# A change to a kernel

A Trainium2 kernel in raw Bass. Each change is traced through the code before it is run; then its result is given, and at the end why.

## The inputs

From the reference program:

~~~python
kernel_name = 'mk_rec_standalone_d1_rec_r8_3a40f9'
~~~

The reference program's inputs, by name, type and shape:

~~~text
r_items: int32 [1024, 50]
r_alias_inputs: int32 [1024, 50]
L0_rec_item_emb: float32 [37501, 128]
L0_rec_adj_values: float32 [450000]
L0_rec_Wq: float32 [128, 128]
L0_rec_bq: float32 [128]
L0_rec_Wk: float32 [128, 128]
L0_rec_bk: float32 [128]
L0_rec_Wv: float32 [128, 128]
L0_rec_bv: float32 [128]
L0_rec_inputs: int32 [256, 50]
L0_rec_adj_indices: int32 [2, 450000]
~~~

## The kernel

This version passes the check below. Parts that the changes do not touch are left out, as marked.

~~~python
import struct
from contextlib import ExitStack
import concourse.bass as bass
from concourse import mybir
F32 = mybir.dt.float32
BF16 = mybir.dt.bfloat16
I32 = mybir.dt.int32
ALU = mybir.AluOpType
ACT = mybir.ActivationFunctionType
AX = mybir.AxisListType
P = 128
N_NODES = 37501
# ... lines 13 to 19 left out
BIN_NODES = 256
BINS = -(-N_NODES // BIN_NODES)
BLOCKS = BINS * BIN_NODES // P
# ... lines 23 to 27 left out
EDGE_COLS = -(-N_EDGES // P)
SETS = 2
PLANES = 3
SORT_COLS = 2048
COLUMN_BITS = 11
PHASES = 18
BLOCK_BITS = 7
TURN_BLOCKS = SORT_COLS // P
BANK_BLOCKS = 4
TURN_BANKS = TURN_BLOCKS // BANK_BLOCKS
# ... lines 38 to 43 stand in the diff
BODY_TILES = BODY_GROUPS * QUARTER
HALF_TILES = 2 * QUARTER
PAD_TILES = -(-BINS * (P - 1) // P)
SET_TILES = ((SORT_COLS - 1) // BODY_TILES * BODY_TILES,)
SET_COLS = (SET_TILES[0] - PAD_TILES, EDGE_COLS - SET_TILES[0] + PAD_TILES)
SET_AT = (0, SET_COLS[0])
SET_TILES += (SET_COLS[1] + PAD_TILES,)
SET_BODIES = tuple(x // BODY_TILES for x in SET_TILES)
BODIES = sum(SET_BODIES)
# ... lines 53 to 58 left out
HIGHS = (BINS - 1) // 16 + 1
# ... lines 60 to 62 left out
COUNT_GROUPS = tuple(-(-x // (COUNT_CHUNKS * COUNT_COLS)) for x in SET_COLS)
COUNT_CHUNK = tuple(x * COUNT_COLS for x in COUNT_GROUPS)
HALF_AT = (0, COUNT_CHUNKS * COUNT_CHUNK[0])
HALF_COLS = COUNT_CHUNKS * sum(COUNT_CHUNK)
EMB_BLOCKS = 3
EMB_TURNS = BLOCKS // EMB_BLOCKS
NORM_BLOCKS = 7
NORM_CHUNKS = BLOCKS // NORM_BLOCKS
SESSION_GROUPS = SESSIONS // P
PART = 10
# ... lines 73 to 84 left out
assert all(x + BINS <= SORT_COLS and y % BODY_TILES == 0 and y <= SORT_COLS for x, y in zip(SET_COLS, SET_TILES))
assert NORM_CHUNKS * NORM_BLOCKS == BLOCKS and NORM_CHUNKS % 2 == 0
assert SCORE_TAIL <= SCORE_COLS and HIGHS * COUNT_COLS <= P
def stage_of(k, j):
    return k * (k - 1) // 2 + k - 1 - j
def turns_before(k, j):
    return 0 if k <= COLUMN_BITS else 2 * (k - COLUMN_BITS) - 1 + (k < PHASES and j < COLUMN_BITS)
def column_bit(j):
    return j - COLUMN_BITS if j >= COLUMN_BITS else j
def before_turn(k, j):
    return COLUMN_BITS <= k < PHASES and (j == 0 or (k > COLUMN_BITS and j == COLUMN_BITS))
# ... lines 96 to 101 stand in the diff
def partners(keys, j, mirrored):
    halves = keys.rearrange("p (b two h) -> p b two h", two=2, h=2 ** j)
    return halves[:, :, 0, :], halves[:, :, 1, ::-1] if mirrored else halves[:, :, 1, :]
def partners_by_direction(keys, j, y):
    parts = keys.rearrange("p (b way c two h) -> p b way c two h", way=2, c=2 ** (y - j - 1), two=2, h=2 ** j)
    return [(parts[:, :, way, :, 0, :], parts[:, :, way, :, 1, :]) for way in range(2)]
# ... lines 108 to 113 left out
def held(engine, value):
    return value if isinstance(value, int) else engine.to_reg(value)
def wait_past(engine, semaphore, value):
    if not (isinstance(value, int) and value <= 0):
        engine.wait_ge(semaphore, value)
def bass_graph_session_scores(
    nc, emb, edge_src, edge_dst, edge_val, items, alias, wq_t, bq, wk, bk, wv_t, bv, scores
):
    sorted_v = nc.dram_tensor("sorted_edges", [P, PLANES, TILES], I32, kind="Internal").ap()
    places_v = nc.dram_tensor("tile_places", [1, TILES], I32, kind="Internal").ap()
# ... lines 124 to 129 left out
    with ctx:
        def sb(name, shape, dt):
            return ctx.enter_context(nc.sbuf_tensor(name, shape, dt))
        def sem(name):
            return ctx.enter_context(nc.semaphore(name))
        table = sb("table", [P, TABLE_WORDS], F32)
        table_b = table[:, :].rearrange("p (j d) -> p j d", d=DIM)
        S = SESSION_GROUPS * LENGTH
        room = sb("room", [P, 12288 + PART * DIM + S + 4 * LENGTH], F32)
        work, side, patterns = room[:, 0:8192], room[:, 8192:12288], room[:, 12288:12288 + PART * DIM]
        def in_table(at, cols, dt=F32):
            return table[:, at:at + cols].bitcast(dt)
        def in_room(at, cols, dt=F32):
            return room[:, at:at + cols].bitcast(dt)
        rows = work[:, 0:2048].rearrange("p (s d) -> p s d", d=DIM)
        places = work[:, 2048:4096].rearrange("p (s n) -> p s n", n=BIN_NODES)
        C = SORT_COLS
        keys = [[in_table(0, C), in_table(C, C)], [in_room(4096, C), in_room(4096 + 2 * C, C)]]
        vals = [[in_table(2 * C, C), in_table(3 * C, C)], [in_room(4096 + C, C), in_room(4096 + 3 * C, C)]]
        swap = [[in_table(4 * C, C // 2, I32), in_table(4 * C + C // 2, C // 2, I32)], [in_room(4096 + 4 * C, C // 2, I32)]]
# ... lines 150 to 157 left out
        near_int = [plane(keys[z][1 - last_keys], z) for z in range(SETS)]
        near_plane = [plane(work[:, 2048:4096], 0, F32), near_int[1].bitcast(F32)]
        place_plane = [plane(work[:, 0:2048], 0)[0:1], plane(room[:, 12288:], 1)[0:1]]
        place_step = [plane(table[:, 4 * C:5 * C], 0)[0:1], plane(keys[1][1 - last_keys], 1)[0:1]]
# ... lines 162 to 165 left out
        at = 5 * C
        src, dst, val, dst_ok, key_high = (
            in_table(at + k * EDGE_COLS, EDGE_COLS, F32 if k == 2 else I32) for k in range(5))
        at += 5 * EDGE_COLS
        halves = in_table(at, HALF_COLS, BF16)
        high, low = halves[:, 0:HALF_COLS], halves[:, HALF_COLS:2 * HALF_COLS]
# ... lines 172 to 177 left out
        high_i, low_i = in_room(4096, EDGE_COLS, I32), in_table(0, EDGE_COLS, I32)
# ... lines 179 to 189 left out
        row_i = patterns[:, 0:256].bitcast(I32)
        zeros_b = patterns[:, 256:320].bitcast(BF16)
        bin_key_i, bin_key, filled = (patterns[:, 320:320 + BINS].bitcast(I32), patterns[:, 320:320 + BINS],
                                      patterns[:, 480:480 + BINS].bitcast(I32))
        col8_i = patterns[:, 640:768].bitcast(I32)
        same_col = patterns[:, 768:896]
        FILLERS = SORT_COLS - min(SET_COLS)
        filler_i = in_room(12288 + 896, FILLERS, I32)
        prod = patterns[:, :].rearrange("p (l d) -> p l d", d=DIM)
        picked_i = room[:, 12288 + PART * DIM:12288 + PART * DIM + S + 2 * LENGTH].bitcast(I32)
        row_f = sb("row_f", [P, BIN_NODES], F32)[:, :]
        no_f = sb("no_f", [P, 1], F32)
        part_i = sb("part_i", [P, 1], I32)
        part_f = sb("part_f", [P, 1], F32)
        part_x = sb("part_x", [P, 2], I32)
        part_xf = sb("part_xf", [P, 2], F32)
# ... lines 206 to 211 stand in the diff
        wq_sb = sb("wq_sb", [DIM, DIM], F32)
        wk_sb = sb("wk_sb", [DIM, DIM + 1], F32)
        wv_sb = sb("wv_sb", [DIM, DIM], F32)
        bq_sb = sb("bq_sb", [DIM, 1], F32)
        bv_sb = sb("bv_sb", [1, DIM], F32)
        spread, counts_masked, missing, bin_step, scratch = (
            work[:, 2560 + k * 192:2560 + k * 192 + n]
            for k, n in enumerate((HIGHS * LOWS, LOWS * COUNT_COLS, BINS, BINS, LOWS * COUNT_COLS)))
        missing_i, bin_step_i = missing.bitcast(I32), bin_step.bitcast(I32)
        folded_counts = counts_masked[:, 0:LOWS]
        edges = [sb(f"edges{h}", [P, PLANES * HALF_TILES], I32) for h in range(4)]
        tile_place = [sb(f"tile_place{h}", [1, HALF_TILES], I32) for h in range(4)]
        items_f, alias_f, picked, match = (
            work[:, 4096 + k * S:4096 + (k + 1) * S] for k in range(4))
        items_i, alias_i = (work[:, 4096 + k * S:4096 + (k + 1) * S].bitcast(I32) for k in range(4, 6))
        at = 12288 + PART * DIM + S + 2 * LENGTH
        group_items = [room[:, at + k * LENGTH:at + (k + 1) * LENGTH].bitcast(I32) for k in range(2)]
# ... lines 229 to 234 left out
        tiny = sb("tiny", [P, 8], F32)
        tiles_done = sb("tiles_done", [1, len(PIECES) - 1], F32)
        turns_done = sb("turns_done", [1, len(PIECES) - 1], I32)
        banks = ctx.enter_context(nc.psum_tensor("banks", [P, 8, 512], F32))
# ... lines 239 to 241 left out
        uppers_ps, marks_ps = turned_ps[:, 0:C // 2], turned_ps[:, C // 2:C].bitcast(I32)
        def product_ps(q, k):
            return banks[:, 2 * (q % 2) + k // 2, 256 * (k % 2):256 * (k % 2) + 256]
        def pair(k):
            return banks[:, 2 * k:2 * k + 2, :].rearrange("p b n -> p (b n)")
# ... lines 247 to 262 left out
        vals_split = [sem(f"vals_split{z}") for z in range(SETS)]
        sort_step = [sem(f"sort_step{z}") for z in range(SETS)]
        compared = [sem(f"compared{z}") for z in range(SETS)]
        swapped = [sem(f"swapped{z}") for z in range(SETS)]
        vals_copied = [sem(f"vals_copied{z}") for z in range(SETS)]
# ... lines 268 to 273 stand in the diff
        near_split = [sem(f"near_split{z}") for z in range(SETS)]
        place_step_made = [sem(f"place_step_made{z}") for z in range(SETS)]
        places_made = [sem(f"places_made{z}") for z in range(SETS)]
        near_turned = [sem(f"near_turned{z}") for z in range(SETS)]
        vals_taken = [sem(f"vals_taken{z}") for z in range(SETS)]
# ... lines 279 to 324 left out
        select_placed = sem("select_placed")
        scored = [sem(f"scored{k}") for k in range(SCORE_SLOTS)]
        taken = [sem(f"taken{k}") for k in range(SCORE_SLOTS)]
        stored = [sem(f"stored{k}") for k in range(SCORE_SLOTS)]
        def piece_of(y, k):
# ... lines 330 to 336 stand in the diff
        ZERO_CHUNKS = -(-(TABLE_WORDS - 5 * C) // ZERO_WORDS)
        ZERO_STAGE = 24
        def uses_before(k, g, i):
            return g * (SCORE_TURNS + (k == 0)) + i
        def all_groups(engine, scores_of):
            @each_turn(engine, (SESSION_GROUPS - 2) // 2)
            def _(i):
# ... lines 344 to 349 left out
        def _(sp):
            for z in range(SETS):
                cols = slice(SET_AT[z], SET_AT[z] + SET_COLS[z])
                sp.dma_start(dst[:, cols], edge_dst[:, cols]).then_inc(dst_loaded[z], 16)
# ... lines 354 to 384 left out
            def _(i):
# ... lines 386 to 395 left out
            def _(g):
                @each_turn(sp, SCORE_TURNS)
                def _(i):
# ... lines 399 to 408 left out
        def _(pool):
            pool.iota(row_i, [[1, BIN_NODES]], base=0, channel_multiplier=0).then_inc(patterns_made, 1)
            pool.iota(part_i[:, :], [[0, 1]], base=0, channel_multiplier=1).then_inc(patterns_made, 1)
            pool.iota(col8_i, [[0, LOWS], [1, COUNT_COLS]], base=0, channel_multiplier=0).then_inc(patterns_made, 1)
            pool.iota(filler_i, [[1, FILLERS]], base=0, channel_multiplier=N_NODES // P - 4).then_inc(patterns_made, 1)
            def gather_rows(y, source):
                @each_turn(pool, BODIES)
                def _(i):
# ... lines 417 to 434 left out
            def _(i):
# ... lines 436 to 449 left out
        def _(pe):
            pe.wait_ge(constants_made, 1)
            HC, LC = HIGHS * COUNT_COLS, LOWS * COUNT_COLS
            for z in range(SETS):
                pe.matmul(counts_ps[z], zeros_b[:, 0:HC], zeros_b[:, 0:LC], start=True, stop=False, skip_group_check=True)
                G = COUNT_GROUPS[z]
                for c in range(COUNT_CHUNKS):
# ... lines 457 to 459 left out
                    for x in range(G):
                        last = pe.matmul(counts_ps[z], highs[:, x::G], lows[:, x::G], start=False, stop=False,
                                         skip_group_check=True)
                    last.then_inc(counted, 1)
                pe.matmul(counts_ps[z], zeros_b[:, 0:HC], zeros_b[:, 0:LC], start=False, stop=True,
                          skip_group_check=True).then_inc(counts_done, 1)
# ... lines 466 to 468 left out
            def turn_keys(z, x, k, j, first_k, first_j):
                if x:
                    pe.wait_ge(swapped[z], halves_done(z, first_k, first_j))
                source = keys[z][(stage_of(k, j) + x + 1) % 2]
                for b in range(TURN_BANKS):
                    pe.wait_ge(compared[z], halves_done(z, k, j) - (z == 0 and b < TURN_BANKS // 2))
                    for m in range(BANK_BLOCKS):
                        cols = slice((b * BANK_BLOCKS + m) * P, (b * BANK_BLOCKS + m + 1) * P)
                        last = pe.transpose(turned_ps[:, cols], source[:, cols], ident[:, :])
                    last.then_inc(keys_turned[z], 1)
            def turn_vals(z, x, k, j):
                source = vals[z][(stage_of(k, j) + 1) % 2]
                for b in range(TURN_BANKS):
                    pe.wait_ge(swapped[z], halves_done(z, k, j) - (z == 0 and b < TURN_BANKS // 2))
                    pe.wait_ge(keys_placed[z], x * TURN_BANKS + b + 1)
                    for m in range(BANK_BLOCKS):
                        cols = slice((b * BANK_BLOCKS + m) * P, (b * BANK_BLOCKS + m + 1) * P)
                        last = pe.transpose(turned_ps[:, cols], source[:, cols], ident[:, :])
                    last.then_inc(vals_turned[z], 1)
            def turn(z, x, k, j, first_k, first_j):
                yield group_of(k, j, 2) + 2
                turn_keys(z, x, k, j, first_k, first_j)
                yield group_of(k, j, 4) + 2
                turn_vals(z, x, k, j)
            def turns(z):
                for k in range(COLUMN_BITS + 1, PHASES + 1):
                    x = 2 * (k - COLUMN_BITS - 1)
                    yield from turn(z, x, k - 1, 0, k - 1, COLUMN_BITS - 1)
                    if k < PHASES:
                        yield from turn(z, x + 1, k, COLUMN_BITS, k, k - 1)
            def multiply(y, i, q):
                pe.wait_ge(gathered[y][q % 4], i * (32 * QUARTER) + (q // 4 + 1) * (16 * QUARTER))
                pe.wait_ge(weights_made[y][q % 4], i * 2 + (q // 4 + 1))
                wait_past(pe, folded[y][(q + 2) % 4], i * 2 + ((q - 2) // 4 + 1))
                for t in range(QUARTER):
                    for h in range(2):
                        last = pe.matmul(
                            product_ps(q, t)[:, h * DIM:(h + 1) * DIM],
# ... lines 507 to 514 stand in the diff
                for q in range(BODY_GROUPS):
                    multiply(0, i, q)
                    while due == i * BODY_GROUPS + q:
                        due = next(turning, None)
            assert due is None
            with pe.Fori(SET_BODIES[0], BODIES) as i:
# ... lines 521 to 523 left out
            def _(i):
# ... lines 525 to 528 left out
            def _(i):
                for k in range(2):
                    pe.wait_ge(normalized[k], i + 1)
                    wait_past(pe, g_placed[k], i)
                    for j in range(NORM_BLOCKS):
                        last = pe.transpose(banks[:, 2 * k + j // 4, (j % 4) * P:(j % 4 + 1) * P],
                                            normed[k][:, j, :], ident[:, :])
                    last.then_inc(g_turned[k], 1)
# ... lines 537 to 539 left out
            def turn_sum(g):
                pe.wait_ge(sess_summed, g + 1)
                pe.transpose(sess_t_ps, sess_sum, ident[:, :]).then_inc(sess_turned, 1)
# ... lines 543 to 548 left out
            def mix(g, parity, parts):
                for x in parts:
                    pe.wait_ge(seq_weighted, g * PARTS + x + 1)
                    for l in range(PART // 2):
                        last = pe.matmul(mix_ps, seq_part(parity, x)[:, l, :], ident[:, :], start=(x == 0 and l == 0),
                                         stop=(x == PARTS - 1 and l == PART // 2 - 1))
                    last.then_inc(seq_mixed, 1)
# ... lines 556 to 559 left out
            def turn_select(g):
                pe.wait_ge(selected, g + 1)
                pe.transpose(select_ps, select, ident[:, :]).then_inc(select_turned, 1)
            def score(k, g, parity, i, col, width):
                wait_past(pe, taken[k], uses_before(k, g, i))
                for h in range(-(-width // 512)):
                    w = min(512, width - 512 * h)
                    last = pe.matmul(banks[:, 2 * k + h, 0:w], select_t[parity],
                                     table[:, bass.ds(col + 512 * h, w)], start=True, stop=True)
                last.then_inc(scored[k], 1)
            def slot(k, g, parity, i):
                score(k, g, parity, i, i * TURN_COLS + k * SCORE_COLS, SCORE_COLS)
            def scores_of(g, parity, more):
                pe.wait_ge(select_placed, g + 1)
                @each_turn(pe, MEET)
                def _(i):
# ... lines 576 to 609 left out
        def _(act):
            for z in range(SETS):
                cols = slice(SET_AT[z], SET_AT[z] + SET_COLS[z])
                halves_of = slice(HALF_AT[z], HALF_AT[z] + SET_COLS[z])
                act.wait_ge(numbers_split, 2 * z + 1)
                act.copy(high[:, halves_of], high_i[:, cols]).then_inc(numbers_turned, 1)
                act.wait_ge(numbers_split, 2 * z + 2)
                act.copy(low[:, halves_of], low_i[:, cols]).then_inc(numbers_turned, 1)
            def copy_vals(z, k, j):
                s = stage_of(k, j)
                if s:
                    act.wait_ge(swapped[z], halves_done(z, k, j + 1) if j < k - 1 else halves_done(z, k - 1, 0))
                act.copy(vals[z][(s + 1) % 2], vals[z][s % 2]).then_inc(vals_copied[z], 1)
            def place_keys(z, x, s, bit, turned_to_tiles):
                into = keys[z][(s + x) % 2]
                for b in range(TURN_BANKS):
                    act.wait_ge(keys_turned[z], x * TURN_BANKS + b + 1)
                    cols = slice(b * 512, b * 512 + 512)
                    if turned_to_tiles:
# ... lines 629 to 631 left out
                        act.activation(to[:, :, 1, :], taken_from[:, :, 1, :], ACT.Copy, scale=-1.0
                                       ).then_inc(keys_placed[z], 1)
                    else:
                        act.activation(into[:, cols], turned_ps[:, cols], ACT.Copy, scale=way[:, bit:bit + 1]
                                       ).then_inc(keys_placed[z], 1)
            def place_vals(z, x, s):
                for b in range(TURN_BANKS):
                    act.wait_ge(vals_turned[z], x * TURN_BANKS + b + 1)
                    last = act.copy(vals[z][(s + 1 - z) % 2][:, b * 512:b * 512 + 512],
                                    turned_ps[:, b * 512:b * 512 + 512])
                last.then_inc(vals_placed if z else vals_copied[z], 1)
            def copy_uppers(k, j):
                s, x = stage_of(k, j), turns_before(k, j)
                bit = column_bit(j)
                if s:
                    act.wait_ge(compared[1], s)
                uppers = keys[1][(s + x) % 2].rearrange("p (b two h) -> p b two h", two=2, h=2 ** bit)[:, :, 1, :]
                act.copy(uppers_ps.rearrange("p (b h) -> p b h", h=2 ** bit), uppers).then_inc(uppers_copied, 1)
# ... lines 650 to 653 left out
            def sort_vals(z):
                act.wait_ge(vals_split[z], 1)
                for k in range(1, PHASES + 1):
                    for j in range(k - 1, -1 if k < PHASES else BLOCK_BITS - 1, -1):
# ... lines 658 to 666 left out
                        if z:
                            if turns_before(k, j):
                                act.wait_ge(vals_placed, turns_before(k, j))
                                act.wait_ge(keys_placed[1], turns_before(k, j) * TURN_BANKS)
# ... lines 671 to 675 left out
            def save_records(z):
# ... lines 677 to 684 left out
                act.wait_ge(swapped[z], halves_done(z, PHASES, BLOCK_BITS))
# ... lines 686 to 691 left out
                act.dma_start(places_v[:, at:at + SET_TILES[z]], place_plane[z]).then_inc(heads_saved[z], 16)
# ... lines 693 to 704 left out
            def store_pieces(y, stored_in, stored):
                for k, turns in enumerate(turns_of):
                    act.wait_ge(folded[y][3], turns)
                    blocks = piece_of(y, k)
                    act.dma_start(stored_in[:, blocks, :], table_b[:, blocks, :]).then_inc(stored, 16)
# ... lines 710 to 719 left out
            def _(i):
                for k in range(2):
                    wait_past(act, summed[k], i)
                    blocks = bass.ds(i * (2 * NORM_BLOCKS) + k * NORM_BLOCKS, NORM_BLOCKS)
                    act.activation(squares[k], table_b[:, blocks, :], ACT.Square).then_inc(squared[k], 1)
# ... lines 725 to 729 left out
            def _(i):
                for k in range(2):
                    act.wait_ge(g_turned[k], i + 1)
                    at = i * (2 * NORM_BLOCKS * P) + k * NORM_BLOCKS * P
                    act.copy(table[:, bass.ds(at, NW)], pair(k)[:, 0:NW]).then_inc(g_placed[k], 1)
# ... lines 735 to 747 left out
            def take(k, g, i, width):
                act.wait_ge(scored[k], uses_before(k, g, i) + 1)
                wait_past(act, stored[k], uses_before(k, g, i) * 16)
                act.copy(out_stage[k][:, 0:width], pair(k)[:, 0:width]).then_inc(taken[k], 1)
            def scores_of(g, parity, more):
                @each_turn(act, MEET)
                def _(i):
# ... lines 755 to 777 left out
        def _(dve):
            steps = [0]
            def done(instruction):
                steps[0] += 1
                instruction.then_inc(dve_step, 1)
                dve.wait_ge(dve_step, steps[0])
            dve.memset(zeros_b, 0.0).then_inc(constants_made, 1)
            done(dve.memset(no_f[:, :], 0.0))
            done(dve.memset(ones_f[:, :], 1.0))
            dve.wait_ge(patterns_made, 4)
# ... lines 788 to 799 stand in the diff
            done(dve.tensor_scalar(part_x[:, 0:1], part_i[:, :], COUNT_COLS - 1, None, ALU.bitwise_and))
            done(dve.tensor_scalar(part_x[:, 1:2], part_i[:, :], 3, None, ALU.logical_shift_right))
            done(dve.tensor_copy(part_xf[:, :], part_x[:, :]))
            done(dve.tensor_copy(col8_f, col8_i))
            done(dve.tensor_scalar(same_col, col8_f, part_xf[:, 0:1], None, ALU.is_equal))
            done(dve.tensor_scalar(same_high[:, :], row_f[:, 0:HIGHS], part_xf[:, 1:2], None, ALU.is_equal))
            for z in range(SETS):
                pads = slice(HALF_AT[z] + SET_COLS[z], HALF_AT[z] + COUNT_CHUNKS * COUNT_CHUNK[z])
                if pads.start < pads.stop:
                    done(dve.memset(high[:, pads], 255.0))
                    done(dve.memset(low[:, pads], 0.0))
            def split_numbers(z):
                cols = slice(SET_AT[z], SET_AT[z] + SET_COLS[z])
                dve.wait_ge(dst_loaded[z], 16)
                done(dve.tensor_scalar(dst_ok[:, cols], dst[:, cols], 0.0, float(N_NODES - 1), ALU.max, ALU.min))
                dve.tensor_scalar(high_i[:, cols], dst_ok[:, cols], 12, None, ALU.logical_shift_right
                                  ).then_inc(numbers_split, 1)
                dve.tensor_scalar(low_i[:, cols], dst_ok[:, cols], 8, LOWS - 1, ALU.logical_shift_right,
                                  ALU.bitwise_and).then_inc(numbers_split, 1)
            def highs_lows(z, c):
                n, w = z * COUNT_CHUNKS + c, COUNT_CHUNK[z]
                cols = slice(HALF_AT[z] + c * w, HALF_AT[z] + (c + 1) * w)
# ... lines 822 to 824 left out
                for h in range(HIGHS):
                    dve.tensor_scalar(is_high[n % 2][:, h * w:(h + 1) * w], high[:, cols], float(h), None, ALU.is_equal)
                for l in range(LOWS):
                    last = dve.tensor_scalar(is_low[n % 2][:, l * w:(l + 1) * w], low[:, cols], float(l), None,
                                             ALU.is_equal)
                last.then_inc(highs_lows_made, 1)
            def clean_sources(z):
                cols = slice(SET_AT[z], SET_AT[z] + SET_COLS[z])
                dve.wait_ge(edges_loaded, 32)
                done(dve.tensor_scalar(key_high[:, cols], src[:, cols], 0.0, float(N_NODES), ALU.is_lt, ALU.mult))
                done(dve.tensor_tensor(src[:, cols], src[:, cols], key_high[:, cols], ALU.add))
                done(dve.tensor_scalar(src[:, cols], src[:, cols], 0.0, float(N_NODES - 1), ALU.max, ALU.min))
            def make_vals(z):
                cols = slice(SET_AT[z], SET_AT[z] + SET_COLS[z])
                done(dve.tensor_tensor(key_high[:, cols], dst_ok[:, cols], dst[:, cols], ALU.is_equal))
                dve.wait_ge(numbers_turned, 2 * SETS)
                done(dve.tensor_tensor(vals[z][0][:, 0:SET_COLS[z]], val[:, cols], key_high[:, cols], ALU.mult))
                dve.memset(vals[z][0][:, SET_COLS[z]:SORT_COLS], 0.0).then_inc(vals_split[z], 1)
                dve.wait_ge(vals_split[z], 1)
            def make_keys(z):
# ... lines 845 to 851 stand in the diff
                                       ALU.bitwise_or))
                done(dve.tensor_scalar(keys[z][0][:, SET_COLS[z]:SORT_COLS], filler_i[:, 0:SORT_COLS - SET_COLS[z]],
                                       LAST_KEY, None, ALU.add))
            HC = HIGHS * COUNT_COLS
            def fill_bins(z):
                dve.wait_ge(counts_done, z + 1)
                done(dve.tensor_tensor(scratch[0:HC, :], counts_ps[z], same_col[0:HC, :], ALU.mult))
                done(dve.tensor_reduce(folded_counts[0:HC, :], scratch[0:HC, :].rearrange(
                    "p (l c) -> p l c", l=LOWS), AX.X, ALU.add))
                dve.tensor_tensor(spread[0:HC, :].rearrange("p (h l) -> p h l", h=HIGHS),
                                  same_high[0:HC, :, None].to_broadcast([HC, HIGHS, LOWS]),
                                  folded_counts[0:HC, None, :].to_broadcast([HC, HIGHS, LOWS]),
                                  ALU.mult).then_inc(spread_made, 1)
                dve.wait_ge(counts_spread, z + 1)
                done(dve.tensor_copy(missing_i, all_counts_ps[z][:, 0:BINS]))
                done(dve.tensor_scalar(missing_i, missing_i, P - 1, None, ALU.bitwise_and))
                done(dve.tensor_scalar(missing_i, missing_i, -1.0, float(P), ALU.mult, ALU.add))
                done(dve.tensor_scalar(missing_i, missing_i, P - 1, None, ALU.bitwise_and))
                done(dve.tensor_copy(missing, missing_i))
                done(dve.tensor_scalar(filled, missing, part_f[:, 0:1], None, ALU.is_gt))
                done(dve.copy_predicated(keys[z][0][:, SET_COLS[z]:SET_COLS[z] + BINS], filled, bin_key))
                done(dve.tensor_scalar(keys[z][0], keys[z][0], way[:, 0:1], None, ALU.mult))
# ... lines 874 to 878 left out
            highs_lows(0, 2)
            make_vals(0)
            make_keys(0)
            highs_lows(0, 3)
            clean_sources(1)
# ... lines 884 to 913 stand in the diff
                marks = [all_marks[:, p * width // 2:(p + 1) * width // 2] for p in range(parts)]
                for part, m in zip(cols, marks):
                    if one_way:
                        pairs = [(*partners(kin[:, part], bit, mirrored), *partners(kout[:, part], bit, mirrored),
                                  m.rearrange("p (b h) -> p b h", h=2 ** bit))]
                    else:
                        m = m.rearrange("p (b way c h) -> p b way c h", way=2, c=2 ** (y - bit - 1), h=2 ** bit)
                        pairs = [(*of, *into, m[:, :, w]) for w, (of, into) in enumerate(zip(
                            partners_by_direction(kin[:, part], bit, y), partners_by_direction(kout[:, part], bit, y)))]
                    if z and one_way:
                        uppers = uppers_ps.rearrange("p (b h) -> p b h", h=2 ** bit)
                        pairs = [(a, uppers[:, :, ::-1] if mirrored else uppers, *more) for a, b, *more in pairs]
# ... lines 926 to 944 stand in the diff
                        h = 2 ** bit
                        into, of = (x.rearrange("p (b two h) -> p b two h", two=2, h=h) for x in (into, of))
                        m = m.rearrange("p (b h) -> p b h", h=h)[:, :, None, :].to_broadcast([P, width // 2 // h, 2, h])
                        if h == 1:
                            into, m, of = into[:, :, :, 0], m[:, :, :, 0], of[:, :, ::-1, 0]
                        else:
                            of = of[:, :, ::-1, :]
                        dve.copy_predicated(into, m, of).then_inc(swapped[z], 1)
                        yield
                        yield
                        continue
                    if one_way:
                        pairs = [(*partners(of, bit, mirrored), *partners(into, bit, mirrored),
                                  m.rearrange("p (b h) -> p b h", h=2 ** bit))]
                    else:
                        m = m.rearrange("p (b way c h) -> p b way c h", way=2, c=2 ** (y - bit - 1), h=2 ** bit)
                        pairs = [(*x, *to, m[:, :, w]) for w, (x, to) in enumerate(zip(
                            partners_by_direction(of, bit, y), partners_by_direction(into, bit, y)))]
                    for a, b, c, d, above in pairs:
                        dve.copy_predicated(c, above, b)
                    yield
                    for a, b, c, d, above in pairs:
                        exchanged = dve.copy_predicated(d, above, a)
                    exchanged.then_inc(swapped[z], 1)
                    yield
            def split_places(z):
                first_keys = sorted_of(keys[z][last_keys].bitcast(I32), z)[0:1]
                dve.tensor_scalar(by_block(place_plane[z]), first_keys, 16, 255 * BIN_NODES,
                                  ALU.logical_shift_right, ALU.bitwise_and).then_inc(place_step_made[z], 1)
                yield
                dve.wait_ge(place_step_made[z], 1)
                dve.tensor_scalar(place_step[z], place_plane[z], float(128 * BIN_NODES),
# ... lines 977 to 983 stand in the diff
                first_keys = sorted_of(keys[1][last_keys], 1)[0:1]
                for k in range(len(PIECES) - 1):
                    if k:
                        dve.wait_ge(ends_counted, k)
                    dve.tensor_scalar(by_block(before_end), first_keys, end_of(k), None, ALU.is_lt).then_inc(ends_marked, 1)
                    yield
                    dve.wait_ge(ends_marked, k + 1)
                    dve.tensor_reduce(tiles_done[:, k:k + 1], before_end, AX.X, ALU.add).then_inc(ends_counted, 1)
                    yield
                dve.wait_ge(ends_counted, len(PIECES) - 1)
                dve.tensor_scalar(turns_done[:, :], tiles_done[:, :], 15.0, None, ALU.add).then_inc(turns_counted, 1)
# ... lines 995 to 997 left out
                dve.tensor_scalar(turns_done[:, :], turns_done[:, :], float(SET_BODIES[0] * 2), None, ALU.add
                                  ).then_inc(turns_counted, 1)
                yield
            def split_keys(z):
                sorted_keys = sorted_of(keys[z][last_keys].bitcast(I32), z)
                dve.tensor_scalar(by_block(src_plane[z]), sorted_keys, 65535, None, ALU.bitwise_and
                                  ).then_inc(src_split[z], 1)
                yield
                dve.tensor_scalar(by_block(near_int[z]), sorted_keys, 16, BIN_NODES - 1,
# ... lines 1007 to 1017 stand in the diff
                    yield from split_places(z)
                    dve.wait_ge(places_made[z], 1)
                    yield from count_ends()
                yield from split_keys(z)
                if z == 0:
                    yield from split_places(z)
            sorting = sort(0)
            for c in range(COUNT_CHUNKS):
                for _ in range(2 * STAGE_SLOTS):
                    next(sorting)
                highs_lows(1, c)
            for _ in range(2 * STAGE_SLOTS):
# ... lines 1030 to 1032 left out
            for _ in sorting:
                pass
# ... lines 1035 to 1038 left out
            def weights(q, t):
                e = edges[q // 2][:, :].bitcast(F32)
                at = q % 2 * QUARTER + t
                return dve.tensor_scalar(places[:, (q % 2) * QUARTER + t, :], row_f, e[:, HALF_TILES + at:HALF_TILES + at + 1],
                                         e[:, 2 * HALF_TILES + at:2 * HALF_TILES + at + 1], ALU.is_equal, ALU.mult)
            def first_weights(y):
                for q in range(2):
                    if q == 0:
                        dve.wait_ge(edges_in[y][0], 32)
                    for t in range(QUARTER):
                        made = weights(q, t)
                    made.then_inc(weights_made[y][q], 1)
            def fold(y, i, q, ahead, between):
                q2, at = (q + 2) % BODY_GROUPS, q % 2 * QUARTER
                _, off = nc.values_load_multi_w_load_instructions(
                    tile_place[q // 2][0:1, at:at + QUARTER], engines=[dve.engine],
                    min_val=0, max_val=TABLE_WORDS - BIN_NODES,
                    skip_runtime_bounds_check_because="the places are computed on the chip, one of BINS")
                dve.wait_ge(products[y][q % 4], i * 2 + (q // 4 + 1))
                for t in range(QUARTER):
# ... lines 1059 to 1063 left out
                    dve.tensor_tensor(into, into, product_ps(q, t), ALU.add).then_inc(
                        folds[y] if t < QUARTER - 1 else folded[y][q % 4], 1)
                    if ahead:
                        if t == 0:
                            dve.wait_ge(edges_in[y][q2 // 2], i * 32 + (32 if q2 > q else 64))
                        made = weights(q2, t)
                    between(q * QUARTER + t)
                if ahead:
                    made.then_inc(weights_made[y][q2 % 4], 1)
# ... lines 1073 to 1104 left out
            def pick(j):
                dve.wait_ge(pick_step, j * 2 + 1)
                dve.scalar_tensor_tensor(
                    out=match_g, in0=alias_g, scalar=row_f[:, bass.ds(j, 1)],
                    in1=items_g[:, :, bass.ds(j, 1)].to_broadcast([P, SESSION_GROUPS, LENGTH]),
                    op0=ALU.is_equal, op1=ALU.mult).then_inc(pick_step, 1)
                dve.wait_ge(pick_step, j * 2 + 2)
                dve.tensor_tensor(picked, picked, match, ALU.add).then_inc(pick_step, 1)
# ... lines 1113 to 1126 left out
            def _(i):
# ... lines 1128 to 1131 left out
                dve.tensor_tensor(part, part, emb_part, ALU.add).then_inc(emb_added, 1)
# ... lines 1133 to 1138 left out
            def _(i):
                for k in range(2):
                    dve.wait_ge(squared[k], i + 1)
                    dve.tensor_reduce(row_scale[:, bass.ds(i * (2 * NORM_BLOCKS) + k * NORM_BLOCKS, NORM_BLOCKS)],
                                      squares[k], AX.X, ALU.add).then_inc(summed[k], 1)
# ... lines 1144 to 1149 left out
            def _(i):
                for k in range(2):
                    wait_past(dve, g_turned[k], i)
                    blocks = bass.ds(i * (2 * NORM_BLOCKS) + k * NORM_BLOCKS, NORM_BLOCKS)
                    dve.tensor_tensor(normed[k], table_b[:, blocks, :],
                                      row_scale[:, blocks][:, :, None].to_broadcast([P, NORM_BLOCKS, DIM]),
                                      ALU.mult).then_inc(normalized[k], 1)
# ... lines 1157 to 1159 left out
            def steps_of(g):
                n = [0]
                def step(instruction):
# ... lines 1163 to 1166 left out
            def add_part(g, parity, x, step):
# ... lines 1168 to 1178 left out
                else:
                    dve.tensor_tensor(sess_sum, sess_sum, part_sum, ALU.add).then_inc(sess_summed, 1)
            def attend(g, parity, step, n):
                mean = 1.0 / (LAYERS + 1)
                dve.wait_ge(sess_turned, g + 1)
                dve.tensor_scalar(turned, sess_t_ps, mean, None, ALU.mult).then_inc(sess_placed, 1)
# ... lines 1185 to 1192 left out
                dve.tensor_scalar(tiny[:, 0:1], tiny[:, 2:3], -float(DIM) ** -0.5, None, ALU.mult).then_inc(att_made, 1)
# ... lines 1194 to 1196 left out
                for x in range(PARTS):
# ... lines 1198 to 1200 left out
                    half = rows_of[:, 0:PART // 2, :]
                    dve.tensor_tensor(half, half, rows_of[:, PART // 2:PART, :], ALU.add).then_inc(seq_weighted, 1)
                dve.wait_ge(seq_mixed, g * PARTS + PARTS)
                dve.tensor_scalar(turned, mix_ps, mean, None, ALU.mult).then_inc(mix_placed, 1)
# ... lines 1205 to 1207 left out
                dve.tensor_scalar(select, emb_ps, tiny[:, 7:8], W_K, ALU.mult, ALU.mult).then_inc(selected, 1)
# ... lines 1209 to 1211 left out
            def take(g, i):
                dve.wait_ge(scored[1], uses_before(1, g, i) + 1)
                wait_past(dve, stored[1], uses_before(1, g, i) * 16)
                dve.tensor_copy(out_stage[1], pair(1)).then_inc(taken[1], 1)
            def scores_of(g, parity, more):
                step, n = steps_of(g + 1)
# ... lines 1218 to 1224 left out
            step, n = steps_of(0)
# ... lines 1226 to 1265 left out
~~~

## The check

Each version is built for the chip and then run in the instruction-level simulator with its race detector on. The run must end, and the outputs must be finite and agree with the reference within bounds. A version can fail by a data race, a semaphore race, a deadlock, NaN or inf, wrong values, a read of memory that it has not written, or a refusal by the build. The simulator fills memory that was never written with NaN and refuses most reads of bytes that still belong to an earlier tile. The race detector takes semaphore waits and drains, with what follows from them, as order. Queue order serves between TensorE's matmuls and transposes, except in the row-tile case below; on another engine it does not order a compute instruction's write after an earlier compute instruction's read, whatever the distance. It also counts as data races, when nothing orders them, two engines on one PSUM bank and 32-partition quadrant, reads included; two matmuls from different row tiles of one tiling mode into one bank and quadrant; and two Pool instructions in which different Q7 cores both read or both write the same 16 partitions, the cores being counted from each operand's start partition. A wait on an engine's compute instruction covers its earlier compute instructions. Most reads of SBUF or PSUM bytes last written under another tensor's name are refused, padding included.

## Change 1, to the kernel above

~~~diff
--- before.py
+++ after.py
@@ -38,6 +38,8 @@
 LOW_BINS = 74
 BIN_SHIFT = 24
 LAST_KEY = float(2 ** 23)
+FIRST_BIN = 12
+FIRST_MARKED = 12
 PIECES = ((129, BINS), (111, 129), (92, 111), (LOW_BINS + 1, 92), (0, 18), (18, 37), (37, 56), (56, LOW_BINS + 1))
 QUARTER = 4
 BODY_GROUPS = 8
@@ -96,6 +98,18 @@
 def halves_done(z, k, j):
     turns = 0 if z else turns_before(k, j) + before_turn(k, j)
     return stage_of(k, j) + 1 + turns
+def one_direction(k, j):
+    return k <= COLUMN_BITS or j < COLUMN_BITS or k == PHASES
+def marked_by_pe(k, j):
+    return stage_of(k, j) >= FIRST_MARKED and not before_turn(k, j) and (k, j) != (PHASES, BLOCK_BITS)
+def stages_to(k, j):
+    return [(y, b) for y in range(1, k + 1) for b in range(y - 1, j - 1 if y == k else -1, -1)]
+def marks_to(k, j):
+    return sum(marked_by_pe(y, b) for y, b in stages_to(k, j))
+def lowers_to(k, j):
+    return sum(marked_by_pe(y, b) and one_direction(y, b) for y, b in stages_to(k, j))
+def stage_before(k, j):
+    return (k, j + 1) if j < k - 1 else (k - 1, 0)
 def group_of(k, j, slot):
     n = stage_of(k, j) * STAGE_SLOTS + turns_before(k, j) * IDLE_SLOTS + slot
     return (-(-(n + 1) * SLOT_TILES // SLOTS) - 1) // QUARTER
@@ -206,6 +220,7 @@
         way_i = sb("way_i", [P, BLOCK_BITS], I32)
         way = sb("way", [P, BLOCK_BITS], F32)
         ident = sb("ident", [P, P], F32)
+        minus = sb("minus", [P, P], F32)
         ones_f = sb("ones_f", [P, P], F32)
         col8_f = same_col
         same_high = sb("same_high", [P, HIGHS], F32)
@@ -268,6 +283,8 @@
         keys_turned = [sem(f"keys_turned{z}") for z in range(SETS)]
         vals_turned = [sem(f"vals_turned{z}") for z in range(SETS)]
         keys_placed = [sem(f"keys_placed{z}") for z in range(SETS)]
+        lowers_made = sem("lowers_made")
+        marks_made = sem("marks_made")
         uppers_copied = sem("uppers_copied")
         vals_placed = sem("vals_placed")
         src_split = [sem(f"src_split{z}") for z in range(SETS)]
@@ -330,7 +347,8 @@
             return slice(PIECES[k][0] * 2, min(PIECES[k][1] * 2, BLOCKS - 1 if y else BLOCKS))
         def end_of(k):
             low, high = PIECES[k]
-            bits = (low + 128 - LOW_BINS + 1) * 2 ** BIN_SHIFT - 1 if low >= LOW_BINS else (high + 1) * 2 ** BIN_SHIFT
+            bits = ((low + 128 - LOW_BINS + FIRST_BIN) * 2 ** BIN_SHIFT - 1 if low >= LOW_BINS
+                    else (high + FIRST_BIN) * 2 ** BIN_SHIFT)
             return struct.unpack("<f", struct.pack("<I", bits))[0]
         HEADS, RESTS = 16 * (PLANES + 1), 16 * PLANES
         ZERO_WORDS = 1024
@@ -507,8 +525,39 @@
                             places[:, (q % 2) * QUARTER + t, h * P:(h + 1) * P],
                             rows[:, q % 4 * QUARTER + t, :], start=True, stop=True)
                 last.then_inc(products[y][q % 4], 1)
-            for _ in turns(0):
-                pass
+            def mark(k, j):
+                s, x, bit = stage_of(k, j), turns_before(k, j), column_bit(j)
+                kin, kout = (keys[0][(s + x + n) % 2].rearrange("p (b two h) -> p b two h", two=2, h=2 ** bit)[:, :, 0, :]
+                             for n in range(2))
+                marks = pair(s % 2)
+                last = stage_before(k, j)
+                pe.wait_ge(swapped[0], halves_done(0, *stage_before(*last)))
+                pe.wait_ge(compared[0], halves_done(0, *last))
+                if x:
+                    pe.wait_ge(keys_placed[0], x * TURN_BANKS)
+                def half(lowers, n):
+                    if bit == COLUMN_BITS - 1:
+                        return lowers[:, 0, n * 512:n * 512 + 512]
+                    blocks = SORT_COLS // 4 >> bit
+                    return lowers[:, n * blocks:(n + 1) * blocks, :]
+                for n in range(2):
+                    pe.matmul(marks[:, n * 512:n * 512 + 512], ident[:, :], half(kin, n), start=True, stop=False,
+                              skip_group_check=True)
+                if one_direction(k, j):
+                    pe.wait_ge(lowers_made, lowers_to(k, j))
+                else:
+                    pe.wait_ge(compared[0], halves_done(0, k, j))
+                for n in range(2):
+                    made = pe.matmul(marks[:, n * 512:n * 512 + 512], minus[:, :], half(kout, n), start=False, stop=True,
+                                     skip_group_check=True)
+                made.then_inc(marks_made, 1)
+            for k, j in stages_to(PHASES, BLOCK_BITS):
+                if marked_by_pe(k, j):
+                    mark(k, j)
+                if before_turn(k, j):
+                    x, first_j = (2 * (k - COLUMN_BITS), COLUMN_BITS - 1) if j == 0 else (2 * (k - COLUMN_BITS) - 1, k - 1)
+                    turn_keys(0, x, k, j, k, first_j)
+                    turn_vals(0, x, k, j)
             turning = turns(1)
             due = next(turning)
             for i in range(SET_BODIES[0]):
@@ -788,12 +837,13 @@
             done(dve.tensor_copy(row_f, row_i))
             done(dve.tensor_copy(part_f[:, :], part_i[:, :]))
             done(dve.tensor_scalar(ident[:, :], row_f[:, 0:P], part_f[:, 0:1], None, ALU.is_equal))
+            done(dve.tensor_scalar(minus[:, :], row_f[:, 0:P], part_f[:, 0:1], -1.0, ALU.is_equal, ALU.mult))
             for y in range(BLOCK_BITS):
                 done(dve.tensor_scalar(way_i[:, y:y + 1], part_i[:, :], y, 1, ALU.logical_shift_right, ALU.bitwise_and))
             done(dve.tensor_copy(way[:, :], way_i[:, :]))
             done(dve.tensor_scalar(way[:, :], way[:, :], -2.0, 1.0, ALU.mult, ALU.add))
             done(dve.tensor_scalar(bin_step_i, row_i[:, 0:BINS], float(LOW_BINS), float(128 - LOW_BINS), ALU.is_ge, ALU.mult))
-            done(dve.scalar_tensor_tensor(out=bin_key_i, in0=row_i[:, 0:BINS], scalar=1.0, in1=bin_step_i,
+            done(dve.scalar_tensor_tensor(out=bin_key_i, in0=row_i[:, 0:BINS], scalar=float(FIRST_BIN), in1=bin_step_i,
                                           op0=ALU.add, op1=ALU.add))
             done(dve.tensor_scalar(bin_key_i, bin_key_i, BIN_SHIFT, None, ALU.logical_shift_left))
             done(dve.tensor_tensor(bin_key_i, bin_key_i, part_i[:, 0:1].to_broadcast([P, BINS]), ALU.bitwise_or))
@@ -845,7 +895,7 @@
                 cols = slice(SET_AT[z], SET_AT[z] + SET_COLS[z])
                 done(dve.tensor_scalar(key_high[:, cols], dst_ok[:, cols], float(LOW_BINS * BIN_NODES),
                                        float((128 - LOW_BINS) * BIN_NODES), ALU.is_ge, ALU.mult))
-                done(dve.scalar_tensor_tensor(out=key_high[:, cols], in0=dst_ok[:, cols], scalar=float(BIN_NODES),
+                done(dve.scalar_tensor_tensor(out=key_high[:, cols], in0=dst_ok[:, cols], scalar=float(FIRST_BIN * BIN_NODES),
                                               in1=key_high[:, cols], op0=ALU.add, op1=ALU.add))
                 done(dve.tensor_scalar(key_high[:, cols], key_high[:, cols], 16, None, ALU.logical_shift_left))
                 done(dve.tensor_tensor(keys[z][0][:, 0:SET_COLS[z]].bitcast(I32), key_high[:, cols], src[:, cols],
@@ -884,30 +934,33 @@
             make_vals(1)
             fill_bins(0)
             compares = [0] * SETS
-            def sort_stage(z, k, j, from_turn):
+            HELD = "held"
+            def sort_stage(z, k, j, from_turn, swaps_before):
                 s, x = stage_of(k, j), turns_before(k, j)
                 bit, y = column_bit(j), k - COLUMN_BITS
                 kin, kout, vout = keys[z][(s + x) % 2], keys[z][(s + x + 1) % 2], vals[z][(s + 1) % 2]
                 vin = turned_ps if from_turn and z == 0 else vals[z][s % 2]
                 mirrored = k <= COLUMN_BITS and j == k - 1
-                one_way = k <= COLUMN_BITS or j < COLUMN_BITS or k == PHASES
+                one_way = one_direction(k, j)
+                by_pe = z == 0 and marked_by_pe(k, j)
                 whole = bit == 0 or (bit == 1 and one_way and not mirrored)
                 if from_turn and z:
                     for _ in range(IDLE_SLOTS):
                         yield
                 if s:
-                    last = (k, j + 1) if j < k - 1 else (k - 1, 0)
+                    last = stage_before(k, j)
                     dve.wait_ge(compared[z], halves_done(z, *last))
                     if z:
                         dve.wait_ge(swapped[z], halves_done(z, *last))
                     elif s > 1:
-                        dve.wait_ge(swapped[z], halves_done(z, *((last[0], last[1] + 1) if last[1] < last[0] - 1
-                                                                 else (last[0] - 1, 0))))
+                        dve.wait_ge(swapped[z], halves_done(z, *stage_before(*last)))
+                        wait_past(dve, marks_made, marks_to(*last))
                 if from_turn:
                     dve.wait_ge(keys_placed[z], x * TURN_BANKS)
                 parts = 2 if z == 0 and before_turn(k, j) else 1
                 width = SORT_COLS // parts
-                all_marks = marks_ps if z and not before_turn(k, j) else swap[z][s % len(swap[z])]
+                all_marks = (pair(s % 2).bitcast(I32) if by_pe else
+                             marks_ps if z and not before_turn(k, j) else swap[z][s % len(swap[z])])
                 if z:
                     dve.wait_ge(uppers_copied, s + 1)
                 cols = [slice(p * width, (p + 1) * width) for p in range(parts)]
@@ -926,19 +979,32 @@
                     elif z:
                         uppers = uppers_ps.rearrange("p (b way c h) -> p b way c h", way=2, c=2 ** (y - bit - 1), h=2 ** bit)
                         pairs = [(a, uppers[:, :, w], *more) for w, (a, b, *more) in enumerate(pairs)]
-                    for w, (a, b, c, d, above) in enumerate(pairs):
-                        dve.tensor_tensor(above, a, b, ALU.is_lt if w else ALU.is_gt).then_inc(sort_step[z], 1)
-                    yield
-                    for w, (a, b, c, d, above) in enumerate(pairs):
-                        dve.tensor_tensor(d if w else c, a, b, ALU.min).then_inc(sort_step[z], 1)
+                    if by_pe:
+                        for w, (a, b, c, d, above) in enumerate(pairs):
+                            lower = dve.tensor_tensor(d if w else c, a, b, ALU.min)
+                        if one_way:
+                            lower.then_inc(lowers_made, 1)
+                    else:
+                        for w, (a, b, c, d, above) in enumerate(pairs):
+                            dve.tensor_tensor(above, a, b, ALU.is_lt if w else ALU.is_gt).then_inc(sort_step[z], 1)
+                        yield
+                        for w, (a, b, c, d, above) in enumerate(pairs):
+                            dve.tensor_tensor(d if w else c, a, b, ALU.min).then_inc(sort_step[z], 1)
+                        compares[z] += 2 * len(pairs)
                     yield
                     for w, (a, b, c, d, above) in enumerate(pairs):
                         highest = dve.tensor_tensor(c if w else d, a, b, ALU.max)
                     highest.then_inc(compared[z], 1)
-                    compares[z] += 2 * len(pairs)
                     yield
+                yield from swaps_before
+                steps_done = compares[z]
+                if by_pe:
+                    yield HELD
                 dve.wait_ge(vals_copied[z], s + 1)
-                dve.wait_ge(sort_step[z], compares[z])
+                if by_pe:
+                    dve.wait_ge(marks_made, marks_to(k, j))
+                else:
+                    dve.wait_ge(sort_step[z], steps_done)
                 for part, m in zip(cols, marks):
                     into, of = vout[:, part], vin[:, part]
                     if whole:
@@ -977,7 +1043,7 @@
                                   float((LOW_BINS - 128) * BIN_NODES), ALU.is_ge, ALU.mult).then_inc(place_step_made[z], 1)
                 yield
                 dve.wait_ge(place_step_made[z], 2)
-                dve.scalar_tensor_tensor(out=place_plane[z], in0=place_plane[z], scalar=float(-BIN_NODES),
+                dve.scalar_tensor_tensor(out=place_plane[z], in0=place_plane[z], scalar=float(-FIRST_BIN * BIN_NODES),
                                          in1=place_step[z], op0=ALU.add, op1=ALU.add).then_inc(places_made[z], 1)
                 yield
             def count_ends():
@@ -1007,11 +1073,18 @@
                                   ALU.logical_shift_right, ALU.bitwise_and).then_inc(near_split[z], 1)
                 yield
             def sort(z):
+                held_swaps = ()
                 for k in range(1, PHASES + 1):
                     for j in range(k - 1, -1 if k < PHASES else BLOCK_BITS - 1, -1):
                         to_tiles = k > COLUMN_BITS and j == k - 1
                         to_runs = COLUMN_BITS < k < PHASES and j == COLUMN_BITS - 1
-                        yield from sort_stage(z, k, j, to_tiles or to_runs)
+                        swaps = sort_stage(z, k, j, to_tiles or to_runs, held_swaps)
+                        held_swaps = ()
+                        for step in swaps:
+                            if step == HELD:
+                                held_swaps = swaps
+                                break
+                            yield
                 dve.wait_ge(compared[z], halves_done(z, PHASES, BLOCK_BITS))
                 dve.wait_ge(swapped[z], halves_done(z, PHASES, BLOCK_BITS))
                 if z:
~~~

### Trace

**Step 1. The hunks in order.**
- Constants `FIRST_BIN = 12` and `FIRST_MARKED = 12` appear. `LOW_BINS = 74`, `BIN_SHIFT = 24` and `LAST_KEY = float(2 ** 23)` stand as context.
- Helpers `one_direction`, `marked_by_pe`, `stages_to`, `marks_to`, `lowers_to` and `stage_before` are new.
- SBUF tensor `minus` [P, P] and semaphores `lowers_made` and `marks_made` are new.
- `end_of` uses `FIRST_BIN` in place of 1.
- PE: `turns(0)` gives way to a loop over all stages that calls `mark` and, before turns, `turn_keys` and `turn_vals`. `mark` writes `pair(s % 2)`, banks 0-1 or 2-3.
- DVE constants: `minus` is made, and `bin_key_i` starts at 12.
- `make_keys`: the offset becomes `FIRST_BIN * BIN_NODES`.
- `sort_stage`: for set 0 marked stages DVE makes min and max only, and the mask is read from PSUM. Swaps are held until the next stage's compares are issued.
- `split_places` subtracts `FIRST_BIN * BIN_NODES`.
- `sort` carries `held_swaps`.

**Step 2. `minus` and the new semaphores.** Who writes `minus` before PE reads it? `done(dve.tensor_scalar(minus...))` precedes the counting work. PE reads it in `mark` after waits on `swapped[0]` and `compared[0]`, which are later DVE increments. A wait on an engine's compute instruction covers its earlier compute instructions, so the order holds.

**Step 3. Does PE's difference make a correct mask?** The mask is lower_in times `ident` plus lower_out times `minus`. In one direction lower_out is the min: no swap gives a - a = 0, a swap gives a - b, which is not zero. In the second way `d if w else c` gets the min, so lower_out is the max, and the difference is nonzero exactly on a swap. The smallest new bin key is 12 << 24, a float with exponent field 24, whose last place is 2^(24-127-23) = 2^-126, the smallest normal. That explains 12: differences stay normal.

**Step 4. Order and deadlock around held swaps.** Take s = 13.
- PE `mark` waits `swapped` for stage 11 and `compared` for stage 12, then issues the ident matmuls, then waits `lowers_made` or `compared` for stage 13.
- DVE issues the compares of 12, the swap of 11, the compares of 13, then `yield from swaps_before`, the swap of 12, which waits `marks_to` of stage 12.
- Stage 13's compares wait `swapped` of 11, already issued, and `marks_made` of 12, which needs only the compares of 12.

No cycle results. `mark` of 13 overwrites the pair last read by the swap of 11, and its first wait covers that. Stage 13's compares overwrite the key buffer read by `mark` of 12; `wait_past(dve, marks_made, marks_to(*last))` covers that.

At (18, 7) `marked_by_pe` is false, so nothing stays held. In the turn stage (11, 0) the held swap is flushed by `swaps_before` and its own swap follows; `turn_keys` needs only `compared` there. This closes too.

**Step 5. Accumulation flags.** Each bank gets `start=True` over 512 columns, then `start=False` over the same 512 columns. The two banks of a pair are separate zero regions. With bit = 10, `half` takes `lowers[:, 0, n*512:...]`; with bit = 0 it takes 512 blocks of width 1. Both halves hold 512 elements.

**Step 6. PSUM mask beside PSUM values.** `vin = turned_ps if from_turn and z == 0`. Stage (12, 10) has `to_runs`, so `from_turn` is true. `before_turn(12, 10)` is false (j is neither 0 nor 11), so it is marked. Its `all_marks` is `pair(s % 2)`, PSUM, and `dve.copy_predicated(c, above, b)` takes `b` from `turned_ps`, PSUM too. (13, 12) is the same. The Trainium skill's PSUM page states that a VectorE instruction may take at most one tensor input from PSUM; given two, the second is read as zeros with no error. Before the change this mask was `swap[0]`, in SBUF. So values exchanged after a turn can become zero, an illegal operand pair. Whether the builder refuses it is not shown; by the skill it runs and gives wrong data.

**Step 7. Where do the fillers sort now?** The lines are `keys[z][0][:, SET_COLS[z]:SORT_COLS]` written as F32 from `filler_i` plus `LAST_KEY`. The float 2^23 + n has bits 0x4B000000 + n, and 0x4B = 75, so a filler carries key bin 75.
- Before: low bins 0..73 had key bins 1..74, so 75 was the largest positive key. High bins had the sign bit and sorted first. Fillers came last.
- After: low bins have 12..85. Key bin 75 belongs to real bin 63, and bins 64..73 (76..85) sort after the fillers.

Do the fillers hurt in the middle? Their values are 0.0 by the `memset` in `make_vals`. Every bin is filled to a multiple of 128, so the remaining fillers are also a multiple of 128 and tiles stay aligned. Their place is (75 - 12) * 256, valid. So their presence alone does no harm.

**Step 8. What is cut off?** `BODY_TILES` = 8 * 4 = 32, so `SET_TILES[0]` = 2047 // 32 * 32 = 2016, and `PAD_TILES` = ceil(147 * 127 / 128) = 146, giving `SET_COLS[0]` = 1870. Real tiles with padding number at most 2016, so at least 32 of the 2048 tiles are fillers, and only 2016 are stored and processed (`places_v[:, at:at + SET_TILES[z]]`). The cut is safe only while fillers sort last.

Now the last 32 tiles are real ones. At about 1870 / 147 = 13 tiles a bin they cover roughly bins 71, 72 and 73 of set 0. Those edges are never gathered or folded. `sorted_of` is left out, but in the passing version it had to keep the leading tiles, since fillers stood at the end. Set 1 loses its tail likewise by 2048 - `SET_TILES[1]`. Nothing in the diff changes `LAST_KEY` or `LOW_BINS`.

**Step 9. Remaining places.** `end_of` with 12 keeps bounds consistent with the new keys: the last counted piece ends at 56 + 12 = 68, below 75. `split_places` subtracts 12 * 256, matching. The bank of `counts_ps` against `pair` is in left-out lines; `mark` starts only at stage 12.

**Step 10. Weighing.** The dropped tail of real edges is certain on every schedule and gives finite, wrong scores for the nodes that lose edges and sessions that use them. The double PSUM input also points to wrong values, with a smaller chance of a build refusal. The ordering of the new semaphores looks sound. The forecast is finite output that disagrees with the reference.

Verdict before the run: it gives wrong values (chance of passing: 9 in 100).

### Result

The version was refused by the build.

~~~text
AssertionError: copy_predicated: mask and data cannot both be in PSUM; an instruction reads at most one non-scalar input from PSUM (copy one to SBUF first)
  line 1106, in _: for _ in sorting:
  line 1083, in sort: for step in swaps:
  line 999, in sort_stage: yield from swaps_before
  line 1030, in sort_stage: dve.copy_predicated(c, above, b)
~~~

## Why change 1 failed

Another version passed the same check. Against the failing version:

~~~diff
--- before.py
+++ after.py
@@ -37,8 +37,8 @@
 TURN_BANKS = TURN_BLOCKS // BANK_BLOCKS
 LOW_BINS = 74
 BIN_SHIFT = 24
-LAST_KEY = float(2 ** 23)
 FIRST_BIN = 12
+LAST_KEY = (LOW_BINS + FIRST_BIN) << BIN_SHIFT
 FIRST_MARKED = 12
 PIECES = ((129, BINS), (111, 129), (92, 111), (LOW_BINS + 1, 92), (0, 18), (18, 37), (37, 56), (56, LOW_BINS + 1))
 QUARTER = 4
@@ -101,7 +101,8 @@
 def one_direction(k, j):
     return k <= COLUMN_BITS or j < COLUMN_BITS or k == PHASES
 def marked_by_pe(k, j):
-    return stage_of(k, j) >= FIRST_MARKED and not before_turn(k, j) and (k, j) != (PHASES, BLOCK_BITS)
+    after_turn = k > COLUMN_BITS and (j == k - 1 or (k < PHASES and j == COLUMN_BITS - 1))
+    return stage_of(k, j) >= FIRST_MARKED and not (before_turn(k, j) or after_turn or (k, j) == (PHASES, BLOCK_BITS))
 def stages_to(k, j):
     return [(y, b) for y in range(1, k + 1) for b in range(y - 1, j - 1 if y == k else -1, -1)]
 def marks_to(k, j):
@@ -533,8 +534,6 @@
                 last = stage_before(k, j)
                 pe.wait_ge(swapped[0], halves_done(0, *stage_before(*last)))
                 pe.wait_ge(compared[0], halves_done(0, *last))
-                if x:
-                    pe.wait_ge(keys_placed[0], x * TURN_BANKS)
                 def half(lowers, n):
                     if bit == COLUMN_BITS - 1:
                         return lowers[:, 0, n * 512:n * 512 + 512]
@@ -900,8 +899,8 @@
                 done(dve.tensor_scalar(key_high[:, cols], key_high[:, cols], 16, None, ALU.logical_shift_left))
                 done(dve.tensor_tensor(keys[z][0][:, 0:SET_COLS[z]].bitcast(I32), key_high[:, cols], src[:, cols],
                                        ALU.bitwise_or))
-                done(dve.tensor_scalar(keys[z][0][:, SET_COLS[z]:SORT_COLS], filler_i[:, 0:SORT_COLS - SET_COLS[z]],
-                                       LAST_KEY, None, ALU.add))
+                done(dve.tensor_scalar(keys[z][0][:, SET_COLS[z]:SORT_COLS].bitcast(I32),
+                                       filler_i[:, 0:SORT_COLS - SET_COLS[z]], LAST_KEY, None, ALU.bitwise_or))
             HC = HIGHS * COUNT_COLS
             def fill_bins(z):
                 dve.wait_ge(counts_done, z + 1)
~~~

The builder's rule, as the message words it, is that an instruction reads at most one non-scalar input from PSUM; the Trainium skill's PSUM page has the same limit for VectorE. The change breaks it in set 0's stages that follow a turn. There `vin = turned_ps if from_turn and z == 0` makes the data operand PSUM. In the failing version `marked_by_pe` excludes, from stage `FIRST_MARKED` on, only `before_turn` stages and the last one, so (12, 10), with `from_turn` true and `before_turn` false, also gets `all_marks = pair(s % 2).bitcast(I32)`, again PSUM. When its held swap is flushed through `yield from swaps_before`, `dve.copy_predicated(c, above, b)` takes mask and data from PSUM, and the build stops. The message does not print the stage; (12, 10) is likely, because (12, 11) comes before a turn and keeps its mask in `swap`.

In the passing kernel the mask of set 0 lay in `swap[z]`, in SBUF. The repair's `after_turn` term removes these stages from `marked_by_pe`, so their masks return to SBUF. That cures the operand clash. The removed `keys_placed` wait in `mark` goes with it, since no marked stage now reads freshly placed keys directly.

On a chip. The build refuses this version, so no program exists and nothing reaches a chip.

The trace in hindsight. Step 6 found the exact instruction and operands, then went wrong at its close: "by the skill it runs and gives wrong data". The ranking in step 10 followed, with "a smaller chance of a build refusal". It held it likelier that a mask and data both in PSUM would get through the builder. An operand pair fixed by the code at build time, and against a stated limit of the engine, is a candidate for refusal and is met before any run. The check's own list names a refusal by the build among the ways to fail.

Steps 7 and 8 named a second fault, fillers under key bin 75 sorting among real bins. No run shows it (not run), but the passing version does not have it: it sets `LAST_KEY = (LOW_BINS + FIRST_BIN) << BIN_SHIFT`, bin 86, and ors it in as integer bits. Step 8's "Set 1 loses its tail likewise" was not worked out in numbers.

Step 4 is wrong in a detail of its example. Stage 11 lies below `FIRST_MARKED`, so its swap is not held: it is issued before the compares of stage 12, not after them, and it reads its mask from `swap`, not from a PSUM pair. The order that step 4 describes holds from s = 14 on wherever both earlier stages are marked, and its finding of no cycle does not depend on the slip.

To carry over. When a change moves a mask or other operand into PSUM, list for every stage where the instruction's remaining tensor inputs lie. Two non-scalar PSUM inputs to one VectorE instruction, as the message words it, are a build refusal here, ranked above any wrong values found further on.
